# A change to a kernel

A Trainium2 kernel in raw Bass. Each change is traced through the code before it is run; then its result is given, and at the end why.

## The inputs

The reference program's inputs, by name, type and shape:

~~~text
x: float32 [4, 512, 512]
itok_BxS_13_99985: int32 [4, 512]
ctx_2048: float32 [4, 512, 512]
L0_attn_Wq: float32 [512, 512]
L0_attn_Wk: float32 [512, 512]
L0_attn_Wv: float32 [512, 512]
L0_attn_Wo: float32 [512, 512]
L0_ffn_w_gate: float32 [512, 2048]
L0_ffn_w_up: float32 [512, 2048]
L0_ffn_w_down: float32 [2048, 512]
~~~

## The kernel

This version passes the check below. Parts that the changes do not touch are left out, as marked.

~~~python
from contextlib import ExitStack
import concourse.bass as bass
from concourse import mybir
F32 = mybir.dt.float32
F32R = mybir.dt.float32r
BF16 = mybir.dt.bfloat16
F16 = mybir.dt.float16
I32 = mybir.dt.int32
ALU = mybir.AluOpType
ACT = mybir.ActivationFunctionType
AX = mybir.AxisListType
P = 128
HEADS = 16
EPS = 1e-5
NEG = -3.0e38
def wait_apart(eng, passed, waits):
    for sem, value in waits:
        eng.wait_ge(sem, value)
    eng.sem_inc(passed, 1)
def matmul3(pe, out, a, b, steps, first=0, last=None):
    chain = [(k, i, j) for k in range(steps) for i, j in ((0, 0), (0, 1), (1, 0))]
    last = len(chain) if last is None else last
    for n in range(first, last):
# ... lines 24 to 29 stand in the diff
    HD = D // HEADS
    SLOTS = P // HD
    HPT = P // HD
# ... lines 33 to 39 stand in the diff
        def sb(name, shape, dt):
# ... lines 41 to 49 stand in the diff
        v_rest = [sb(f"v_rest{i}", [P, D], F32) for i in range(2)]
        v_tail = sb("v_tail", [P, NB - 1, D], F32)
        probs = [sb(f"probs{i}", [P, T], F32) for i in range(RS_)]
# ... lines 53 to 61 stand in the diff
        rsum = sb("rsum", [P, NB, HEADS], F32)
        c_up = sb("c_up", [P, NB, HEADS], F32)
        n_up = sb("n_up", [P, NB, HEADS], F32)
        den = sb("den", [P, NB, HEADS], F32)
        den2 = sb("den2", [P, NB, HEADS], F32)
        rinv = sb("rinv", [P, NB, HEADS], F32)
        z = [sb(f"z{i}", [P, D], F32) for i in range(2)]
        x1 = [sb(f"x1_{i}", [P, D], F32) for i in range(2)]
        idx = sb("idx", [P, NB], I32)
        s_sc = [sem(f"s_sc{i}") for i in range(2)]
        s_idx = sem("s_idx")
# ... lines 73 to 78 stand in the diff
        s_xh = sem("s_xh")
        s_xl = sem("s_xl")
        s_xres = sem("s_xres")
        s_vp = sem("s_vp")
        s_v0 = sem("s_v0")
        s_vr = sem("s_vr")
        s_v1 = sem("s_v1")
        s_v2 = sem("s_v2")
        s_sf = sem("s_sf")
        s_sfe = sem("s_sfe")
        s_pj = sem("s_pj")
        s_pjh = sem("s_pjh")
        s_pjl = sem("s_pjl")
        s_dw = sem("s_dw")
        s_st = [sem("s_stq"), sem("s_stk")]
        s_S = sem("s_S")
        s_mx = sem("s_mx")
        s_nm = sem("s_nm")
        s_e = sem("s_e")
        s_T = sem("s_T")
        s_hi = sem("s_hi")
        s_lo = sem("s_lo")
# ... lines 101 to 108 stand in the diff
        s_wo = sem("s_wo")
# ... lines 110 to 133 stand in the diff
                    pool.indirect_dma_start(sorted_rows, bass.IndirectOffsetOnAxis(idx[:, r:r + 1], 0),
# ... lines 135 to 173 stand in the diff
                if last == 3 * KT:
                    ins.then_inc(s_pj, 1)
            def scores(b, u):
                m, h, r = units[u]
# ... lines 178 to 202 stand in the diff
                for n, (j, half, part) in enumerate(chain):
# ... lines 204 to 251 stand in the diff
            def split_proj(b, g):
                side = g % 2
                act.wait_ge(s_pj, b * 2 * NM + g + 1)
                act.wait_ge(s_dw, b * 2 * NM * 32 + max(g - 1, 0) * 32)
                act.activation(qk_hl[side][0][:, :], PJ[:, :], ACT.Copy,
                               scale=(scale if side == 0 else 1.0)).then_inc(s_pjh, 1)
            def exps(b, u):
                m, h, r = units[u]
                c = m * HPT + h
# ... lines 261 to 303 stand in the diff
            def split_proj(b, g):
                side = g % 2
                dve.wait_ge(s_pjh, b * 2 * NM + g + 1)
                dve.scalar_tensor_tensor(out=qk_hl[side][1][:, :], in0=PJ[:, :],
                                         scalar=(scale if side == 0 else 1.0),
                                         in1=qk_hl[side][0][:, :].bitcast(F32), op0=ALU.mult,
                                         op1=ALU.subtract).then_inc(s_pjl, 1)
            def maxima(b, u):
# ... lines 312 to 318 stand in the diff
                if r < NB - 1:
                    dve.tensor_scalar(nmax[:, r, c:c + 1], smax[:, r, c:c + 1], 0.0, -1.0, ALU.max,
                                      ALU.mult).then_inc(s_nm, 1)
                else:
                    dve.tensor_scalar(nmax[:, r, c:c + 1], smax[:, r, c:c + 1], -1.0, None,
                                      ALU.mult).then_inc(s_nm, 1)
# ... lines 325 to 407 stand in the diff
        sb = lambda n, shape: ctx.enter_context(nc.sbuf_tensor(f"{name}_{n}", shape, F32))
        self.stats = sb("stats", [P, ring, 6])
        self.mv = sb("mv", [P, ring, 2])
        self.var = sb("var", [P, ring, 1])
        self.r = sb("r", [P, ring, 1])
        self.half = sb("half", [P, 1])
        self.s_half = ctx.enter_context(nc.semaphore(f"{name}_s_half"))
        self.s_passed = [ctx.enter_context(nc.semaphore(f"{name}_s_passed{i}")) for i in range(2)]
        self.s_st = ctx.enter_context(nc.semaphore(f"{name}_s_stats"))
        self.s_mv = ctx.enter_context(nc.semaphore(f"{name}_s_mv"))
        self.s_ve = ctx.enter_context(nc.semaphore(f"{name}_s_ve"))
        self.s_r = ctx.enter_context(nc.semaphore(f"{name}_s_r"))
# ... lines 420 to 429 stand in the diff
    def rstd(self, pool, n, i):
        wait_apart(pool, self.s_passed[1], [(self.s_mv, n + 1)])
        pool.tensor_scalar(self.var[:, i, :], self.mv[:, i, 1:2], EPS, None, ALU.add).then_inc(self.s_ve, 1)
        pool.wait_ge(self.s_ve, n + 1)
        pool.tensor_tensor(self.r[:, i, :], self.var[:, i, :], self.half[:, :], ALU.pow).then_inc(self.s_r, 1)
def setup(nc, w_dram, w_split, ident, D):
    KT = D // P
    wh, wl = w_split
    n_w = len(w_dram)
    with ExitStack() as ctx:
        raw = [ctx.enter_context(nc.sbuf_tensor(f"w_raw{i}", [P, KT, D], F32)) for i in range(n_w)]
        s_w = [ctx.enter_context(nc.semaphore(f"s_w{i}")) for i in range(n_w)]
        s_id = ctx.enter_context(nc.semaphore("s_id"))
        s_wh = ctx.enter_context(nc.semaphore("s_wh"))
# ... lines 444 to 449 left out
        def _(pool):
            pool.memset(ident[:, :], 0.0).then_inc(s_id, 1)
            pool.wait_ge(s_id, 1)
            pool.affine_select(out=ident[:, :], in_=ident[:, :], compare_op=ALU.not_equal, fill=1.0, base=0,
                               pattern=[[-1, P]], channel_multiplier=1).then_inc(s_id, 1)
        @block.scalar
        def _(act):
            for i in range(n_w):
                act.wait_ge(s_w[i], 16)
                act.activation(wh[i][:, :, :], raw[i][:, :, :], ACT.Copy).then_inc(s_wh, 1)
        @block.vector
        def _(dve):
            for i in range(n_w):
                dve.wait_ge(s_wh, i + 1)
                dve.tensor_tensor(wl[i][:, :, :], raw[i][:, :, :], wh[i][:, :, :].bitcast(F32), ALU.subtract)
def route(nc, tok_dram, idx_all, tile_expert, sorted_rows, N, E, VOCAB, D):
# ... lines 466 to 468 left out
    with ExitStack() as ctx:
        def sb(name, shape, dt=F32):
            return ctx.enter_context(nc.sbuf_tensor(name, shape, dt))
# ... lines 472 to 476 left out
        before = sb("before", [P, P], BF16)
# ... lines 478 to 497 left out
        s_c = ctx.enter_context(nc.semaphore("s_rc"))
# ... lines 499 to 504 left out
        def _(sp):
            sp.dma_start(tok[:, :], tok_dram).then_inc(s_tok, 16)
            sp.wait_ge(s_c, 1)
            with sp.Fori(0, NS) as t:
# ... lines 509 to 511 left out
        def _(pool):
            pool.memset(zero[:, :], 0.0).then_inc(s_c, 1)
            pool.memset(ones[:, :], 1.0).then_inc(s_c, 1)
            pool.memset(before[:, :], 1.0).then_inc(s_c, 1)
            pool.iota(tile_i[:, :], [[P, NS]], base=0, channel_multiplier=0).then_inc(s_c, 1)
            pool.wait_ge(s_c, 4)
            pool.affine_select(out=before[:, :], in_=before[:, :], compare_op=ALU.is_gt, fill=0.0, base=0,
                               pattern=[[1, P]], channel_multiplier=-1).then_inc(s_c, 1)
        @block.tensor
        def _(pe):
            pe.wait_ge(s_c, 5)
# ... lines 523 to 528 left out
        def _(dve):
            count = [0]
            def step(ins):
                count[0] += 1
                ins.then_inc(s_v, 1)
                dve.wait_ge(s_v, count[0])
# ... lines 535 to 540 left out
            step(dve.tensor_tensor(onehot[:, :, :], ge[:, 0:E, :], ge[:, 1:E + 1, :], ALU.subtract))
            step(dve.tensor_copy(onehot_bf[:, :, :], onehot[:, :, :]))
            while count[0] < N_ONEHOT:
                step(dve.memset(run[count[0] % 2][:, :, :], 0.0))
# ... lines 545 to 548 left out
            while shift < NT:
                step(dve.tensor_tensor(run[1 - i][:, :, NT:], run[i][:, :, NT:],
                                       run[i][:, :, NT - shift:2 * NT - shift], ALU.add))
                shift, i = 2 * shift, 1 - i
            step(dve.tensor_tensor(rank[:, :, :], run[i][:, :, NT:], total[:, :, :], ALU.subtract))
            step(dve.tensor_tensor(at[:, :, :], inside[:, :, :], rank[:, :, :], ALU.add))
            step(dve.tensor_scalar(n_pad[:, :], run[i][:, :, 2 * NT - 1], float(P - 1), None, ALU.add))
# ... lines 556 to 559 left out
            for e in range(1, E):
                step(dve.tensor_tensor(base[:, e:e + 1], base[:, e - 1:e], rows_f[:, e - 1:e], ALU.add))
            step(dve.tensor_tensor(at2[:, :, :], at[:, :, :], base[:, :].unsqueeze(2).broadcast_to([P, E, NT]),
                                   ALU.add))
            step(dve.tensor_tensor(at[:, :, :], at2[:, :, :], onehot[:, :, :], ALU.mult))
            step(dve.tensor_reduce(pos[:, :], at[:, :, :].rearrange("p e t -> p t e"), AX.X, ALU.add))
# ... lines 566 to 569 left out
            step(dve.tensor_reduce(expert_f[:, :], past[:, :, :].rearrange("p e t -> p t e"), AX.X, ALU.add))
            step(dve.tensor_copy(tile_expert[:, :], expert_f[:, :]))
def experts(nc, big, ident, tile_expert, ctx_t, sorted_rows, out_rows, N, E, D):
    KT = D // P
    NS = N // P + E - 1
    m_hl = [b[:, 0:E * KT * D].rearrange("p (e k n) -> p e k n", e=E, k=KT) for b in big]
    src = sorted_rows.rearrange("(t p) d -> t p d", p=P)
    dst = out_rows.rearrange("(t p) d -> t p d", p=P)
    with ExitStack() as ctx:
        def sb(name, shape, dt=F32):
            return ctx.enter_context(nc.sbuf_tensor(name, shape, dt))
        def sem(name):
            return ctx.enter_context(nc.semaphore(name))
        raw = [sb(f"m_raw{i}", [P, KT, D]) for i in range(2)]
        rows = [sb(f"rows{i}", [P, D]) for i in range(2)]
        xt = [[sb(f"xt_{h}{i}", [P, KT, P], F32R) for i in range(2)] for h in ("hi", "lo")]
        sg = [sb(f"sg{i}", [P, D]) for i in range(2)]
        gu = [sb(f"gu{i}", [P, D]) for i in range(2)]
        gt = [[sb(f"gt_{h}{i}", [P, KT, P], F32R) for i in range(2)] for h in ("hi", "lo")]
        y = [sb(f"y{i}", [P, D]) for i in range(2)]
        bank = [ctx.enter_context(nc.psum_tensor(f"e_bank{i}", [P, 512], F32)) for i in range(8)]
        XB, UB, GB, YB = bank[0:2], bank[2:4], bank[4:6], bank[6:8]
# ... lines 592 to 594 left out
        s_xT, s_xh, s_xl = sem("s_xT"), sem("s_xTh"), sem("s_xTl")
# ... lines 596 to 635 left out
        def _(pe):
            def x_transposes(n, i):
                pe.wait_ge(s_rows[i], (n - i) * 8 + 16)
                pe.wait_ge(s_xl, n - 1 if not isinstance(n, int) or n > 1 else 0)
                for k in range(KT):
                    ins = pe.transpose(XB[i][:, k * P:(k + 1) * P], rows[i][:, k * P:(k + 1) * P], ident[:, :])
                ins.then_inc(s_xT, 1)
            def gu_transposes(n, i):
# ... lines 644 to 646 left out
                for k in range(KT):
                    ins = pe.transpose(GB[i][:, k * P:(k + 1) * P], gu[i][:, k * P:(k + 1) * P], ident[:, :])
                ins.then_inc(s_gT, 1)
# ... lines 650 to 653 left out
            def step(n, i, where):
                pe.wait_ge(s_ml, E)
                pe.wait_ge(s_xl, n + 1)
# ... lines 657 to 674 left out
        def _(act):
            for e in range(E):
                act.wait_ge(s_raw[e % 2], 16 * (e // 2 + 1))
                act.activation(m_hl[0][:, e, :, :], raw[e % 2][:, :, :], ACT.Copy).then_inc(s_mh, 1)
            def x_hi(n, i):
# ... lines 680 to 682 left out
                act.activation(xt[0][i][:, :, :].rearrange("p k t -> p (k t)"), XB[i][:, :],
                               ACT.Copy).then_inc(s_xh, 1)
            def step(n, i, where):
# ... lines 686 to 696 left out
                act.activation(gt[0][i][:, :, :].rearrange("p k t -> p (k t)"), GB[i][:, :],
                               ACT.Copy).then_inc(s_gh, 1)
# ... lines 699 to 707 left out
        def _(dve):
# ... lines 709 to 712 left out
            def lo(dst_hl, banks, i, s_in, s_out, n):
                dve.wait_ge(s_in, n + 1)
                dve.tensor_tensor(dst_hl[1][i][:, :, :].rearrange("p k t -> p (k t)"), banks[i][:, :],
                                  dst_hl[0][i][:, :, :].rearrange("p k t -> p (k t)").bitcast(F32),
                                  ALU.subtract).then_inc(s_out, 1)
# ... lines 718 to 727 left out
def norm_and_turn(nc, big, x2, ident, idx_all, x1_rows, expert_rows, N, D):
    KT = D // P
    NT = N // P
    G = 4
    xt = [b[:, 0:KT * N].rearrange("p (k n) -> p k n", k=KT) for b in big]
    with ExitStack() as ctx:
        def sb(name, shape, dt=F32):
            return ctx.enter_context(nc.sbuf_tensor(name, shape, dt))
        def sem(name):
            return ctx.enter_context(nc.semaphore(name))
        x1 = [sb(f"x1r{i}", [P, D]) for i in range(G)]
# ... lines 739 to 742 left out
        ln = LayerNorm(nc, ctx, "ln2", D)
        bank = [ctx.enter_context(nc.psum_tensor(f"n_bank{i}", [P, 512], F32)) for i in range(4)]
        s_x1 = [sem(f"s_x1r{i}") for i in range(G)]
        s_yg = [sem(f"s_yg{i}") for i in range(G)]
        s_idx, s_x2 = sem("s_idx2"), sem("s_x2")
        s_z = [sem(f"s_z2_{i}") for i in range(G)]
# ... lines 749 to 773 left out
        def _(dve):
            def lo(c, r):
                dve.wait_ge(s_th, c * G + r + 1)
                t = xt[1][:, :, bass.ds((c * G + r) * P, P)]
                h = xt[0][:, :, bass.ds((c * G + r) * P, P)].bitcast(F32)
                dve.tensor_tensor(t, bank[r][:, :].rearrange("p (k t) -> p k t", k=KT), h,
                                  ALU.subtract).then_inc(s_tl[r], 1)
# ... lines 781 to 792 left out
        def _(pe):
            with pe.Fori(0, NT // G) as c:
                for r in range(G):
                    pe.wait_ge(s_x2, c * G + r + 1)
                    pe.wait_ge(s_tl[r], c)
                    for k in range(KT):
                        ins = pe.transpose(bank[r][:, k * P:(k + 1) * P],
# ... lines 800 to 810 left out
def ffn(nc, big, x2, gate, up, down, out_rows, N, D, I):
    KT = D // P
    J = 4
    TW = 512
    RW = TW // P
    CH = J * P
# ... lines 817 to 822 left out
    with ExitStack() as ctx:
        def sb(name, shape, dt=F32):
            return ctx.enter_context(nc.sbuf_tensor(name, shape, dt))
        def sem(name):
            return ctx.enter_context(nc.semaphore(name))
        w_raw = [sb(f"fw_raw{i}", [P, D]) for i in range(RING)]
        wg = [sb(f"wg_{h}", [P, J, KT, P], F32R) for h in ("hi", "lo")]
        wu = [sb(f"wu_{h}", [P, J, KT, P], F32R) for h in ("hi", "lo")]
        wd = [sb(f"wd_{h}", [P, J, D], F32R) for h in ("hi", "lo")]
# ... lines 832 to 836 left out
        hs = [sb(f"hs_{x}", [P, J, TW], F32R) for x in ("hi", "lo")]
        ln = LayerNorm(nc, ctx, "ln3", D)
        bank = [ctx.enter_context(nc.psum_tensor(f"f_bank{i}", [P, 512], F32)) for i in range(8)]
        GB, UB, YB = bank[0:2], bank[2:4], bank[4:8]
# ... lines 841 to 845 left out
        s_x3, s_out = sem("s_x3"), sem("s_fout")
# ... lines 847 to 965 left out
        def _(dve):
# ... lines 967 to 993 left out
            def choose(c, r):
# ... lines 995 to 1007 left out
                for j, (op, least) in enumerate(((ALU.is_ge, 1.5), (ALU.is_ge, 0.5), (ALU.is_le, 0.5),
                                                 (ALU.is_le, 1.5))):
                    ins = dve.scalar_tensor_tensor(out=hr[:, j, :], in0=wins[:, j, :], scalar=least,
# ... lines 1011 to 1057 left out
def build(nc, x, x_t, tok, ctx_t, wq, wk, wv, wo, gate, up, down, out):
    B, T, D = x.shape
# ... lines 1060 to 1063 left out
    KT = D // P
# ... lines 1065 to 1071 left out
    with ExitStack() as ctx:
        def sb(name, shape, dt):
            return ctx.enter_context(nc.sbuf_tensor(name, shape, dt))
        ident = sb("ident", [P, P], F32)
# ... lines 1076 to 1078 left out
        with ExitStack() as wctx:
            w_split = [[wctx.enter_context(nc.sbuf_tensor(f"w{n}_{h}", [P, KT, D], F32R)) for n in "qkvo"]
# ... lines 1081 to 1085 left out
        big = [sb(f"big_{h}", [P, max(E * KT * D, KT * N)], F32R) for h in ("hi", "lo")]
# ... lines 1087 to 1122 left out
~~~

## The check

Each version is built for the chip and then run in the instruction-level simulator with its race detector on. The run must end, and the outputs must be finite and agree with the reference within bounds. A version can fail by a data race, a semaphore race, a deadlock, NaN or inf, wrong values, a read of memory that it has not written, or a refusal by the build. The simulator fills memory that was never written with NaN and refuses most reads of bytes that still belong to an earlier tile.

## Change 1, to the kernel above

~~~diff
--- before.py
+++ after.py
@@ -24,6 +24,7 @@
         k, i, j = chain[n]
         ins = pe.matmul(out, a(k, i), b(k, j), start=(n == 0), stop=(n == len(chain) - 1))
     return ins
+CFG = dict(ahead=(2, 1, -1, -1, -2), rings=(3, 3), t3=False, order=(3, 2, 1, 0))
 def attention(nc, w_split, ident, idx_all, x_t, x_rows, x1_rows, sorted_rows, scratch, B, T, D):
     KT = D // P
     NB = T // P
@@ -33,7 +34,8 @@
     NM = D // P
     UPM = HPT * NB
     UPB = NM * UPM
-    RS_, PR = 3, 3
+    AHEAD_S, AHEAD_MAX, AHEAD_HI, AHEAD_LO, AHEAD_V = CFG["ahead"]
+    RS_, PR = CFG["rings"]
     scale = 1.0 / float(T) ** 0.5
     wh, wl = w_split
     with ExitStack() as ctx:
@@ -41,9 +43,10 @@
             return ctx.enter_context(nc.sbuf_tensor(name, shape, dt))
         def sem(name):
             return ctx.enter_context(nc.semaphore(name))
-        x_raw = sb("x_raw", [P, KT, T], F32)
+        x_raw = sb("x_raw", [P, KT * T], F32)
+        x_turned = x_raw[:, :].rearrange("p (k t) -> p k t", k=KT)
+        x_res = x_raw[:, :].rearrange("p (r d) -> p r d", r=NB)
         x_hl = [sb("x_hi", [P, KT, T], F32R), sb("x_lo", [P, KT, T], F32R)]
-        x_res = sb("x_res", [P, NB, D], F32)
         qk_hl = [[sb(f"{n}_{h}", [P, T], F32R) for h in ("hi", "lo")] for n in "qk"]
         stack = [[sb(f"{n}_stack{i}", [P, HPT, T], F32R) for i in range(2)] for n in "qk"]
         v3 = sb("v3", [P, NB, 3, D], BF16)
@@ -53,9 +56,10 @@
         pt_hi = [sb(f"pt_hi{i}", [P, T], F16) for i in range(PR)]
         pt_lo = [sb(f"pt_lo{i}", [P, T], F16) for i in range(PR)]
         o_raw = sb("o_raw", [P, NB, HEADS, HD], F32)
-        o_tmp = sb("o_tmp", [P, NB - 1, HEADS, HD], F32)
+        o_tmp = [sb(f"o_tmp{i}", [P, NB - 1, HPT, HD], F32) for i in range(2)]
         ot_hl = [[sb(f"ot_{h}{i}", [P, KT, P], F32R) for i in range(2)] for h in ("hi", "lo")]
         mask = sb("mask", [P, T], F32)
+        minus_one = sb("minus_one", [P, 1], F32)
         ones_bf = sb("ones_bf", [P, P], BF16)
         smax = sb("smax", [P, NB, HEADS], F32)
         nmax = sb("nmax", [P, NB, HEADS], F32)
@@ -73,6 +77,8 @@
         ln = LayerNorm(nc, ctx, "ln1", D)
         bank = [ctx.enter_context(nc.psum_tensor(f"bank{i}", [P, 512], F32)) for i in range(8)]
         S, TP, OB, PJ = bank[0:3], bank[3:5], bank[5:7], bank[7]
+        VB, SF, OT, WB = bank[0:4], bank[0:3], bank[5:7], (bank[4], bank[7])
+        SR, TR, OR = len(S), len(TP), len(OB)
         s_const = sem("s_const")
         s_passed, s_passed_sp = sem("s_passed"), sem("s_passed_sp")
         s_xraw = sem("s_xraw")
@@ -101,8 +107,8 @@
         s_pv = sem("s_pv")
         s_oe = sem("s_oe")
         s_c = sem("s_c")
-        s_t = sem("s_t")
-        s_on = sem("s_on")
+        s_t = [sem("s_t_pool"), sem("s_t_dve")]
+        s_on = [sem("s_on_pool"), sem("s_on_dve")]
         s_ot = sem("s_ot")
         s_oth = sem("s_oth")
         s_otl = sem("s_otl")
@@ -110,24 +116,61 @@
         s_z = sem("s_z")
         s_x1 = sem("s_x1")
         s_x1d = [sem(f"s_x1d{i}") for i in range(2)]
-        units = [(u // UPM, (u // NB) % HPT, NB - 1 - u % NB) for u in range(UPB)]
+        units = [(u // UPM, (u // NB) % HPT, CFG['order'][u % NB]) for u in range(UPB)]
+        starts = {2: (0, 3), 3: (4, 3), 4: (12, 2), 5: (18, 2), 6: (26, 2), 7: (32, 2), 8: (46, 2), 9: (52, 2)}
+        pieces = {}
+        for g, (first, n) in starts.items():
+            for i in range(0, 3 * KT, n):
+                pieces[first + i // n] = (g, i, i + n)
+        split_at = {first + 3 * KT // n: g for g, (first, n) in starts.items()}
+        x_split_at = {39 + 2 * k: k for k in range(KT)}
         def cols(r):
             return (r + 1) * P
+        def norm_heads(eng, side, b, m):
+            per_batch = (NM - 1, 1)[side]
+            n = (b * per_batch + (m if side == 0 else 0)) * 6
+            hs = slice(m * HPT, (m + 1) * HPT)
+            count = [0]
+            def link(ins):
+                count[0] += 1
+                ins.then_inc(s_t[side], 1)
+                eng.wait_ge(s_t[side], n + count[0])
+            eng.wait_ge(s_e, b * UPB + (m + 1) * UPM)
+            eng.wait_ge(s_c, b * NM + m + 1)
+            eng.wait_ge(s_oe, b * NM + m + 1)
+            link(eng.tensor_tensor(den[:, :, hs], c_up[:, :, hs], n_up[:, :, hs], ALU.mult))
+            link(eng.tensor_tensor(den2[:, :, hs], den[:, :, hs], rsum[:, :, hs], ALU.add))
+            if side == 0:
+                link(eng.tensor_tensor(rinv[:, :, hs], den2[:, :, hs],
+                                       minus_one[:, :].unsqueeze(2).broadcast_to([P, NB, HPT]), ALU.pow))
+            else:
+                link(eng.reciprocal(rinv[:, :, hs], den2[:, :, hs]))
+            link(eng.tensor_tensor(o_tmp[side][:, :, :, :],
+                                   v_tail[:, :, m * P:(m + 1) * P].rearrange("p r (h d) -> p r h d", h=HPT),
+                                   c_up[:, 0:NB - 1, hs].unsqueeze(3).broadcast_to([P, NB - 1, HPT, HD]), ALU.mult))
+            link(eng.tensor_tensor(o_raw[:, 0:NB - 1, hs, :], o_raw[:, 0:NB - 1, hs, :], o_tmp[side][:, :, :, :],
+                                   ALU.add))
+            ins = eng.tensor_tensor(o_raw[:, :, hs, :], o_raw[:, :, hs, :],
+                                    rinv[:, :, hs].unsqueeze(3).broadcast_to([P, NB, HPT, HD]), ALU.mult)
+            ins.then_inc(s_on[side], 1)
         block = ctx.enter_context(nc.Block())
         @block.gpsimd
         def _(pool):
             pool.memset(mask[:, :], 1.0).then_inc(s_const, 1)
             ln.start(pool)
             pool.memset(ones_bf[:, :], 1.0).then_inc(s_const, 1)
+            pool.memset(minus_one[:, :], -1.0).then_inc(s_const, 1)
             for r in range(NB):
                 pool.memset(n_up[:, r, :], float((NB - 1 - r) * P)).then_inc(s_const, 1)
-            pool.wait_ge(s_const, 2 + NB)
+            pool.wait_ge(s_const, 3 + NB)
             pool.affine_select(out=mask[:, T - P:T], in_=mask[:, T - P:T], compare_op=ALU.is_ge, fill=0.0,
                                base=0, pattern=[[-1, P]], channel_multiplier=1).then_inc(s_const, 1)
             with pool.Fori(0, B) as b:
                 for i in range(2):
                     pool.wait_ge(s_sc[i], b * (NB // 2) * 16)
                 pool.tensor_copy(idx[:, :], idx_all[:, bass.ds(b * NB, NB)]).then_inc(s_idx, 1)
+                for m in range(NM - 1):
+                    norm_heads(pool, 0, b, m)
                 for r in range(NB):
                     ln.rstd(pool, b * NB + r, r)
                     wait_apart(pool, ln.s_passed[1], [(s_x1, b * NB + r + 1)] + [(s_idx, b + 1)] * (r == 0))
@@ -135,39 +178,53 @@
                                             x1[r % 2][:, :], None).then_inc(s_sc[r % 2], 16)
             for i in range(2):
                 pool.wait_ge(s_sc[i], B * (NB // 2) * 16)
-        NCONST = 3 + NB
+        NCONST = 4 + NB
         @block.sync
         def _(sp):
-            with sp.Fori(0, B) as b:
-                sp.wait_ge(s_xl, b * KT)
-                sp.dma_start(x_raw[:, :, :], x_t[b]).then_inc(s_xraw, 16)
-                for g in range(2 * NM):
-                    m, side = g // 2, g % 2
-                    hd = scratch[side]
-                    sp.wait_ge(s_pjh, b * 2 * NM + g + 1)
-                    sp.dma_start(hd[0], qk_hl[side][0][:, :].bitcast(F32)).then_inc(s_dw, 16)
-                    sp.wait_ge(s_pjl, b * 2 * NM + g + 1)
-                    sp.dma_start(hd[1], qk_hl[side][1][:, :].bitcast(F32)).then_inc(s_dw, 16)
-                    wait_apart(sp, s_passed_sp, [(s_dw, (b * 2 * NM + g + 1) * 32)])
-                    sp.wait_ge(s_S, b * UPB + max(m - 1, 0) * UPM)
-                    order = (0, 1, 0, 1) if side == 0 else (0, 0, 1, 1)
-                    for slot, half in enumerate(order):
-                        sp.dma_start(stack[side][m % 2][slot * HD:(slot + 1) * HD, :, :].bitcast(F32),
-                                     hd[half].rearrange("(h r) t -> r h t", r=HD)).then_inc(s_st[side], 16)
-                    if g == 1:
-                        sp.wait_ge(s_z, b * NB)
-                        sp.dma_start(x_res[:, :, :], x_rows[b]).then_inc(s_xres, 16)
+            def stack_up(b, g):
+                m, side = g // 2, g % 2
+                hd = scratch[side]
+                sp.wait_ge(s_pjh, b * 2 * NM + g + 1)
+                sp.dma_start(hd[0], qk_hl[side][0][:, :].bitcast(F32)).then_inc(s_dw, 16)
+                sp.wait_ge(s_pjl, b * 2 * NM + g + 1)
+                sp.dma_start(hd[1], qk_hl[side][1][:, :].bitcast(F32)).then_inc(s_dw, 16)
+                wait_apart(sp, s_passed_sp, [(s_dw, (b * 2 * NM + g + 1) * 32)])
+                sp.wait_ge(s_S, b * UPB + max(m - 1, 0) * UPM)
+                order = (0, 1, 0, 1) if side == 0 else (0, 0, 1, 1)
+                for slot, half in enumerate(order):
+                    sp.dma_start(stack[side][m % 2][slot * HD:(slot + 1) * HD, :, :].bitcast(F32),
+                                 hd[half].rearrange("(h r) t -> r h t", r=HD)).then_inc(s_st[side], 16)
+            def batch(b, more):
+                if more:
+                    sp.wait_ge(s_z, b * NB)
+                    sp.dma_start(x_turned, x_t[b + 1]).then_inc(s_xraw, 16)
+                for g in range(2, 2 * NM):
+                    stack_up(b, g)
+                sp.wait_ge(s_xl, (b + 1 + more) * KT)
+                if not more:
+                    sp.wait_ge(s_z, b * NB)
+                sp.dma_start(x_res, x_rows[b]).then_inc(s_xres, 16)
+                if more:
+                    stack_up(b, 2 * NM)
+                    stack_up(b, 2 * NM + 1)
                 for r in range(NB):
                     sp.wait_ge(s_x1, b * NB + r + 1)
                     sp.dma_start(x1_rows[b][:, r, :], x1[r % 2][:, :]).then_inc(s_x1d[r % 2], 16)
+            sp.dma_start(x_turned, x_t[0]).then_inc(s_xraw, 16)
+            stack_up(0, 0)
+            stack_up(0, 1)
+            with sp.Fori(0, B - 1) as b:
+                batch(b, True)
+            batch(B - 1, False)
             for i in range(2):
                 sp.wait_ge(s_x1d[i], B * NB // 2 * 16)
         @block.tensor
         def _(pe):
             pe.wait_ge(s_const, NCONST)
             def project(b, g, first, last):
-                m, side = g // 2, g % 2
+                m, side = g // 2 % NM, g % 2
                 if first == 0:
+                    pe.wait_ge(s_xl, (b + 1 + g // (2 * NM)) * KT)
                     pe.wait_ge(s_pjl, b * 2 * NM + g)
                 ins = matmul3(pe, PJ[:, :], lambda k, i: (wh, wl)[i][side][:, k, m * P:(m + 1) * P],
                               lambda k, j: x_hl[j][:, k, :], KT, first, last)
@@ -178,25 +235,25 @@
                 if u % UPM == 0:
                     for side in range(2):
                         pe.wait_ge(s_st[side], (b * NM + m + 1) * 16 * SLOTS)
-                if u >= 3:
-                    pe.wait_ge(s_e, b * UPB + u - 2)
-                pe.matmul(S[u % 3][:, 0:cols(r)], stack[0][m % 2][:, h, r * P:(r + 1) * P],
+                if u >= SR:
+                    pe.wait_ge(s_e, b * UPB + u - SR + 1)
+                pe.matmul(S[u % SR][:, 0:cols(r)], stack[0][m % 2][:, h, r * P:(r + 1) * P],
                           stack[1][m % 2][:, h, 0:cols(r)], start=True, stop=True).then_inc(s_S, 1)
             def transposes(b, u):
                 _, _, r = units[u]
                 pe.wait_ge(s_e, b * UPB + u + 1)
-                if u >= 2:
-                    pe.wait_ge(s_lo, b * UPB + u - 1)
+                if u >= TR:
+                    pe.wait_ge(s_lo, b * UPB + u - TR + 1)
                 for j in range(r + 1):
-                    ins = pe.transpose(TP[u % 2][:, j * P:(j + 1) * P], probs[u % RS_][:, j * P:(j + 1) * P],
+                    ins = pe.transpose(TP[u % TR][:, j * P:(j + 1) * P], probs[u % RS_][:, j * P:(j + 1) * P],
                                        ident[:, :])
                 ins.then_inc(s_T, 1)
             def values(b, u):
                 m, h, r = units[u]
-                if u % UPM == 0 and m >= 2:
-                    pe.wait_ge(s_oe, b * NM + m - 1)
+                if u % UPM == 0 and m >= OR:
+                    pe.wait_ge(s_oe, b * NM + m - OR + 1)
                 pe.wait_ge(s_lo, b * UPB + u + 1)
-                out = OB[m % 2][:, (h * NB + r) * HD:(h * NB + r + 1) * HD]
+                out = OB[m % OR][:, (h * NB + r) * HD:(h * NB + r + 1) * HD]
                 c = (m * HPT + h) * HD
                 chain = [(j, half, part) for j in range(r + 1)
                          for half, part in ((0, 0), (0, 1), (0, 2), (1, 0), (1, 1))]
@@ -204,48 +261,65 @@
                     p = (pt_hi, pt_lo)[half][u % PR][:, j * P:(j + 1) * P]
                     ins = pe.matmul(out, p, v3[:, j, part, c:c + HD], start=(n == 0), stop=(n == len(chain) - 1))
                 ins.then_inc(s_pv, 1)
-            with pe.Fori(0, B) as b:
-                pe.wait_ge(s_xl, (b + 1) * KT)
-                for j in range(NB):
-                    matmul3(pe, bank[j][:, :], lambda k, i: x_hl[i][:, k, j * P:(j + 1) * P],
-                            lambda k, i: (wh, wl)[i][2][:, k, :], KT).then_inc(s_vp, 1)
-                project(b, 0, 0, 3 * KT)
+            def v_product(j):
+                matmul3(pe, VB[j][:, :], lambda k, i: x_hl[i][:, k, j * P:(j + 1) * P],
+                        lambda k, i: (wh, wl)[i][2][:, k, :], KT).then_inc(s_vp, 1)
+            def v_sums(b):
+                pe.wait_ge(s_v2, (b + 1) * NB)
                 for n in range(NB - 1):
-                    j = NB - 1 - n
-                    if n == 0:
-                        pe.wait_ge(s_z, b * NB)
-                        pe.wait_ge(s_v2, (b + 1) * NB)
                     for part in range(3):
-                        ins = pe.matmul(bank[4 + n][:, :], ones_bf[:, :], v3[:, j, part, :],
+                        ins = pe.matmul(SF[n][:, :], ones_bf[:, :], v3[:, NB - 1 - n, part, :],
                                         start=(part == 0), stop=(part == 2))
                     ins.then_inc(s_sf, 1)
-                project(b, 1, 0, 3 * KT)
+            def turn_heads(b, r):
+                if r == 0:
+                    pe.wait_ge(s_on[0], (b + 1) * (NM - 1))
+                    pe.wait_ge(s_on[1], b + 1)
+                if r >= 2:
+                    pe.wait_ge(s_otl, b * NB + r - 1)
+                for k in range(KT):
+                    ins = pe.transpose(OT[r % 2][:, k * P:(k + 1) * P],
+                                       o_raw[:, r, k * HPT:(k + 1) * HPT, :].rearrange("p h d -> p (h d)"),
+                                       ident[:, :])
+                ins.then_inc(s_ot, 1)
+            def out_product(b, r):
+                pe.wait_ge(s_otl, b * NB + r + 1)
+                if r >= 2:
+                    pe.wait_ge(s_z, b * NB + r - 1)
+                matmul3(pe, WB[r % 2][:, :], lambda k, i: ot_hl[i][r % 2][:, k, :],
+                        lambda k, i: (wh, wl)[i][3][:, k, :], KT).then_inc(s_wo, 1)
+            def batch(b, more):
                 pe.wait_ge(s_sfe, (b + 1) * (NB - 1))
-                for u in range(-2, UPB + 2):
-                    if u + 2 < UPB:
-                        scores(b, u + 2)
+                for u in range(-AHEAD_S, UPB - AHEAD_V):
+                    if u + AHEAD_S < UPB:
+                        scores(b, u + AHEAD_S)
+                    if u == 0:
+                        pe.wait_ge(s_z, b * NB)
                     if 0 <= u < UPB:
                         transposes(b, u)
-                    if u >= 2:
-                        values(b, u - 2)
-                    if u >= 0 and u // UPM + 1 < NM:
-                        s, m = u % UPM, u // UPM + 1
-                        if s < 4:
-                            project(b, 2 * m, 3 * s, 3 * s + 3)
-                        elif 5 <= s < 9:
-                            project(b, 2 * m + 1, 3 * s - 15, 3 * s - 12)
-                for r in range(NB + 1):
-                    if r < NB:
-                        pe.wait_ge(s_on, b * NB + r + 1)
-                        for k in range(KT):
-                            ins = pe.transpose(bank[r][:, k * P:(k + 1) * P],
-                                               o_raw[:, r, k * HPT:(k + 1) * HPT, :].rearrange("p h d -> p (h d)"),
-                                               ident[:, :])
-                        ins.then_inc(s_ot, 1)
-                    if r >= 1:
-                        pe.wait_ge(s_otl, b * NB + r)
-                        matmul3(pe, bank[3 + r][:, :], lambda k, i: ot_hl[i][(r - 1) % 2][:, k, :],
-                                lambda k, i: (wh, wl)[i][3][:, k, :], KT).then_inc(s_wo, 1)
+                    if u in pieces and (more or pieces[u][0] < 2 * NM):
+                        project(b, *pieces[u])
+                    if u + AHEAD_V >= 0:
+                        values(b, u + AHEAD_V)
+                if more:
+                    for j in range(NB):
+                        v_product(j)
+                turn_heads(b, 0)
+                turn_heads(b, 1)
+                if more:
+                    v_sums(b + 1)
+                for r in range(NB):
+                    out_product(b, r)
+                    if r + 2 < NB:
+                        turn_heads(b, r + 2)
+            project(0, 0, 0, 3 * KT)
+            project(0, 1, 0, 3 * KT)
+            for j in range(NB):
+                v_product(j)
+            v_sums(0)
+            with pe.Fori(0, B - 1) as b:
+                batch(b, True)
+            batch(B - 1, False)
         @block.scalar
         def _(act):
             act.wait_ge(s_const, NCONST)
@@ -261,43 +335,60 @@
                 act.wait_ge(s_nm, b * UPB + u + 1)
                 if u >= RS_:
                     act.wait_ge(s_T, b * UPB + u - RS_ + 1)
-                act.activation(probs[u % RS_][:, 0:cols(r)], S[u % 3][:, 0:cols(r)], ACT.Exp,
+                act.activation(probs[u % RS_][:, 0:cols(r)], S[u % SR][:, 0:cols(r)], ACT.Exp,
                                bias=nmax[:, r, c:c + 1], accum_out=rsum[:, r, c:c + 1]).then_inc(s_e, 1)
             def hi(b, u):
                 _, _, r = units[u]
                 act.wait_ge(s_T, b * UPB + u + 1)
                 if u >= PR:
                     act.wait_ge(s_pv, b * UPB + u - PR + 1)
-                act.activation(pt_hi[u % PR][:, 0:cols(r)], TP[u % 2][:, 0:cols(r)], ACT.Copy).then_inc(s_hi, 1)
-            with act.Fori(0, B) as b:
+                act.activation(pt_hi[u % PR][:, 0:cols(r)], TP[u % TR][:, 0:cols(r)], ACT.Copy).then_inc(s_hi, 1)
+            def x_split(b, k):
                 act.wait_ge(s_xraw, (b + 1) * 16)
-                for k in range(KT):
-                    act.activation(x_hl[0][:, k, :], x_raw[:, k, :], ACT.Copy).then_inc(s_xh, 1)
-                for j in range(NB):
-                    act.wait_ge(s_vp, b * NB + j + 1)
-                    act.activation(v3[:, j, 0, :], bank[j][:, :], ACT.Copy).then_inc(s_v0, 1)
-                    act.wait_ge(s_vr, b * NB + j + 1)
-                    act.activation(v3[:, j, 1, :], v_rest[j % 2][:, :], ACT.Copy).then_inc(s_v1, 1)
-                split_proj(b, 0)
-                split_proj(b, 1)
-                for u in range(UPB + 1):
+                act.activation(x_hl[0][:, k, :], x_turned[:, k, :], ACT.Copy).then_inc(s_xh, 1)
+            def v_split(b, j):
+                act.wait_ge(s_vp, b * NB + j + 1)
+                act.activation(v3[:, j, 0, :], VB[j][:, :], ACT.Copy).then_inc(s_v0, 1)
+                act.wait_ge(s_vr, b * NB + j + 1)
+                act.activation(v3[:, j, 1, :], v_rest[j % 2][:, :], ACT.Copy).then_inc(s_v1, 1)
+            def above(b, m):
+                act.wait_ge(s_nm, b * UPB + (m + 1) * UPM)
+                act.activation(c_up[:, :, m * HPT:(m + 1) * HPT], nmax[:, :, m * HPT:(m + 1) * HPT],
+                               ACT.Exp).then_inc(s_c, 1)
+            def batch(b, more):
+                for u in range(UPB - AHEAD_HI):
                     if u < UPB:
                         exps(b, u)
-                    if u >= 1:
-                        hi(b, u - 1)
-                    if u // UPM + 1 < NM:
-                        if u % UPM == 4:
-                            split_proj(b, 2 * (u // UPM + 1))
-                        elif u % UPM == 9:
-                            split_proj(b, 2 * (u // UPM + 1) + 1)
-                act.wait_ge(s_nm, (b + 1) * UPB)
-                act.activation(c_up[:, :, :], nmax[:, :, :], ACT.Exp).then_inc(s_c, 1)
+                    if u + AHEAD_HI >= 0:
+                        hi(b, u + AHEAD_HI)
+                    if u in split_at and (more or split_at[u] < 2 * NM):
+                        split_proj(b, split_at[u])
+                    if more and u in x_split_at:
+                        if x_split_at[u] == 0:
+                            act.wait_ge(s_pj, (b + 1) * 2 * NM)
+                        x_split(b + 1, x_split_at[u])
+                    if u % UPM == 1 and UPM < u < UPB:
+                        above(b, u // UPM - 1)
+                above(b, NM - 1)
+                if more:
+                    act.wait_ge(s_pv, (b + 1) * UPB)
+                    for j in range(NB):
+                        v_split(b + 1, j)
                 for r in range(NB):
                     act.wait_ge(s_ot, b * NB + r + 1)
                     if r >= 2:
                         act.wait_ge(s_wo, b * NB + r - 1)
-                    act.activation(ot_hl[0][r % 2][:, :, :].rearrange("p k t -> p (k t)"), bank[r][:, :],
+                    act.activation(ot_hl[0][r % 2][:, :, :].rearrange("p k t -> p (k t)"), OT[r % 2][:, :],
                                    ACT.Copy).then_inc(s_oth, 1)
+            for k in range(KT):
+                x_split(0, k)
+            split_proj(0, 0)
+            split_proj(0, 1)
+            for j in range(NB):
+                v_split(0, j)
+            with act.Fori(0, B - 1) as b:
+                batch(b, True)
+            batch(B - 1, False)
         @block.vector
         def _(dve):
             dve.wait_ge(s_const, NCONST)
@@ -312,7 +403,7 @@
                 m, h, r = units[u]
                 c = m * HPT + h
                 wait_apart(dve, s_passed, [(s_S, b * UPB + u + 1)])
-                dve.tensor_tensor_reduce(out=S[u % 3][:, 0:cols(r)], in0=S[u % 3][:, 0:cols(r)],
+                dve.tensor_tensor_reduce(out=S[u % SR][:, 0:cols(r)], in0=S[u % SR][:, 0:cols(r)],
                                          in1=mask[:, T - cols(r):T], scale=1.0, scalar=NEG, op0=ALU.mult,
                                          op1=ALU.max, accum_out=smax[:, r, c:c + 1]).then_inc(s_mx, 1)
                 dve.wait_ge(s_mx, b * UPB + u + 1)
@@ -325,83 +416,86 @@
             def lo(b, u):
                 _, _, r = units[u]
                 dve.wait_ge(s_hi, b * UPB + u + 1)
-                dve.tensor_tensor(pt_lo[u % PR][:, 0:cols(r)], TP[u % 2][:, 0:cols(r)],
+                dve.tensor_tensor(pt_lo[u % PR][:, 0:cols(r)], TP[u % TR][:, 0:cols(r)],
                                   pt_hi[u % PR][:, 0:cols(r)], ALU.subtract).then_inc(s_lo, 1)
             def copy_out(b, m):
                 dve.wait_ge(s_pv, b * UPB + (m + 1) * UPM)
                 dve.tensor_copy(o_raw[:, :, m * HPT:(m + 1) * HPT, :].rearrange("p r h d -> p h r d"),
-                                OB[m % 2][:, :].rearrange("p (h r d) -> p h r d", h=HPT, r=NB)).then_inc(s_oe, 1)
-            def link(ins, b, n):
-                ins.then_inc(s_t, 1)
-                dve.wait_ge(s_t, b * CH + n)
-            CH = 5
-            with dve.Fori(0, B) as b:
-                for k in range(KT):
-                    dve.wait_ge(s_xh, b * KT + k + 1)
-                    dve.tensor_tensor(x_hl[1][:, k, :], x_raw[:, k, :], x_hl[0][:, k, :].bitcast(F32),
-                                      ALU.subtract).then_inc(s_xl, 1)
-                for j in range(NB):
-                    dve.wait_ge(s_v0, b * NB + j + 1)
-                    dve.tensor_tensor(v_rest[j % 2][:, :], bank[j][:, :], v3[:, j, 0, :],
-                                      ALU.subtract).then_inc(s_vr, 1)
-                    dve.wait_ge(s_v1, b * NB + j + 1)
-                    dve.tensor_tensor(v3[:, j, 2, :], v_rest[j % 2][:, :], v3[:, j, 1, :],
-                                      ALU.subtract).then_inc(s_v2, 1)
-                split_proj(b, 0)
+                                OB[m % OR][:, :].rearrange("p (h r d) -> p h r d", h=HPT, r=NB)).then_inc(s_oe, 1)
+            def x_split(b, k):
+                dve.wait_ge(s_xh, b * KT + k + 1)
+                dve.tensor_tensor(x_hl[1][:, k, :], x_turned[:, k, :], x_hl[0][:, k, :].bitcast(F32),
+                                  ALU.subtract).then_inc(s_xl, 1)
+            def v_split(b, j):
+                dve.wait_ge(s_v0, b * NB + j + 1)
+                dve.tensor_tensor(v_rest[j % 2][:, :], VB[j][:, :], v3[:, j, 0, :], ALU.subtract).then_inc(s_vr, 1)
+                dve.wait_ge(s_v1, b * NB + j + 1)
+                dve.tensor_tensor(v3[:, j, 2, :], v_rest[j % 2][:, :], v3[:, j, 1, :],
+                                  ALU.subtract).then_inc(s_v2, 1)
+            def v_above(b):
                 for n in range(NB - 1):
                     r = NB - 2 - n
                     dve.wait_ge(s_sf, b * (NB - 1) + n + 1)
                     if n == 0:
-                        dve.tensor_copy(v_tail[:, r, :], bank[4 + n][:, :]).then_inc(s_sfe, 1)
+                        dve.tensor_copy(v_tail[:, r, :], SF[n][:, :]).then_inc(s_sfe, 1)
                     else:
                         dve.wait_ge(s_sfe, b * (NB - 1) + n)
-                        dve.tensor_tensor(v_tail[:, r, :], bank[4 + n][:, :], v_tail[:, r + 1, :],
+                        dve.tensor_tensor(v_tail[:, r, :], SF[n][:, :], v_tail[:, r + 1, :],
                                           ALU.add).then_inc(s_sfe, 1)
-                split_proj(b, 1)
-                for u in range(-1, UPB + 1):
-                    if u + 1 < UPB:
-                        maxima(b, u + 1)
-                    if u >= 1:
-                        lo(b, u - 1)
-                    if u >= 0 and u // UPM + 1 < NM:
-                        if u % UPM == 4:
-                            split_proj(b, 2 * (u // UPM + 1))
-                        elif u % UPM == 9:
-                            split_proj(b, 2 * (u // UPM + 1) + 1)
-                    if u % UPM == 5 and u >= UPM:
+            def turned_lo(b, r):
+                dve.wait_ge(s_oth, b * NB + r + 1)
+                if r >= 2:
+                    dve.wait_ge(s_wo, b * NB + r - 1)
+                dve.tensor_tensor(ot_hl[1][r % 2][:, :, :].rearrange("p k t -> p (k t)"), OT[r % 2][:, :],
+                                  ot_hl[0][r % 2][:, :, :].rearrange("p k t -> p (k t)").bitcast(F32),
+                                  ALU.subtract).then_inc(s_otl, 1)
+            def add_x(b, r):
+                dve.wait_ge(s_wo, b * NB + r + 1)
+                dve.wait_ge(s_xres, (b + 1) * 16)
+                dve.tensor_tensor(z[r % 2][:, :], WB[r % 2][:, :], x_res[:, r, :], ALU.add).then_inc(s_z, 1)
+                ln.statistics(dve, z[r % 2], s_z, b * NB + r + 1, b * NB + r, r)
+            def norm_rows(b, r):
+                dve.wait_ge(s_x1d[r % 2], (b * (NB // 2) + r // 2) * 16)
+                dve.wait_ge(s_sc[r % 2], (b * (NB // 2) + r // 2) * 16)
+                ln.scale(dve, z[r % 2], x1[r % 2], b * NB + r, r, s_x1)
+            def batch(b, more):
+                for u in range(-AHEAD_MAX, UPB - AHEAD_LO):
+                    if u + AHEAD_MAX < UPB:
+                        maxima(b, u + AHEAD_MAX)
+                    if u + AHEAD_LO >= 0:
+                        lo(b, u + AHEAD_LO)
+                    if u in split_at and (more or split_at[u] < 2 * NM):
+                        split_proj(b, split_at[u])
+                    if more and u in x_split_at:
+                        x_split(b + 1, x_split_at[u])
+                    if u % UPM == 1 - AHEAD_V and UPM <= u < UPB:
                         copy_out(b, u // UPM - 1)
-                dve.wait_ge(s_c, b + 1)
-                dve.wait_ge(s_e, (b + 1) * UPB)
-                link(dve.tensor_tensor(den[:, :, :], c_up[:, :, :], n_up[:, :, :], ALU.mult), b, 1)
-                link(dve.tensor_tensor(den2[:, :, :], den[:, :, :], rsum[:, :, :], ALU.add), b, 2)
-                link(dve.reciprocal(rinv[:, :, :], den2[:, :, :]), b, 3)
-                up = c_up[:, 0:NB - 1, :].unsqueeze(3).broadcast_to([P, NB - 1, HEADS, HD])
-                link(dve.tensor_tensor(o_tmp[:, :, :, :], v_tail[:, :, :].rearrange("p r (h d) -> p r h d", h=HEADS),
-                                       up, ALU.mult), b, 4)
                 copy_out(b, NM - 1)
-                dve.wait_ge(s_oe, (b + 1) * NM)
-                link(dve.tensor_tensor(o_raw[:, 0:NB - 1, :, :], o_raw[:, 0:NB - 1, :, :], o_tmp[:, :, :, :],
-                                       ALU.add), b, 5)
+                norm_heads(dve, 1, b, NM - 1)
+                if more:
+                    for j in range(NB):
+                        v_split(b + 1, j)
+                turned_lo(b, 0)
+                turned_lo(b, 1)
+                if more:
+                    v_above(b + 1)
                 for r in range(NB):
-                    dve.tensor_tensor(o_raw[:, r, :, :], o_raw[:, r, :, :],
-                                      rinv[:, r, :].unsqueeze(2).broadcast_to([P, HEADS, HD]), ALU.mult).then_inc(s_on, 1)
-                for r in range(NB + 1):
-                    if r < NB:
-                        dve.wait_ge(s_oth, b * NB + r + 1)
-                        if r >= 2:
-                            dve.wait_ge(s_wo, b * NB + r - 1)
-                        dve.tensor_tensor(ot_hl[1][r % 2][:, :, :].rearrange("p k t -> p (k t)"), bank[r][:, :],
-                                          ot_hl[0][r % 2][:, :, :].rearrange("p k t -> p (k t)").bitcast(F32),
-                                          ALU.subtract).then_inc(s_otl, 1)
+                    add_x(b, r)
+                    if r + 2 < NB:
+                        turned_lo(b, r + 2)
                     if r >= 1:
-                        q = r - 1
-                        dve.wait_ge(s_wo, b * NB + q + 1)
-                        dve.wait_ge(s_xres, (b + 1) * 16)
-                        dve.wait_ge(s_x1d[q % 2], (b * (NB // 2) + q // 2) * 16)
-                        dve.wait_ge(s_sc[q % 2], (b * (NB // 2) + q // 2) * 16)
-                        dve.tensor_tensor(z[q % 2][:, :], bank[4 + q][:, :], x_res[:, q, :],
-                                          ALU.add).then_inc(s_z, 1)
-                        ln.norm(dve, z[q % 2], x1[q % 2], s_z, b * NB + q + 1, b * NB + q, q, s_x1)
+                        norm_rows(b, r - 1)
+                norm_rows(b, NB - 1)
+            for k in range(KT):
+                x_split(0, k)
+            split_proj(0, 0)
+            split_proj(0, 1)
+            for j in range(NB):
+                v_split(0, j)
+            v_above(0)
+            with dve.Fori(0, B - 1) as b:
+                batch(b, True)
+            batch(B - 1, False)
 class LayerNorm:
     def __init__(self, nc, ctx, name, D, ring=4):
         self.D = D
@@ -420,10 +514,14 @@
     def start(self, pool):
         pool.memset(self.half[:, :], -0.5).then_inc(self.s_half, 1)
     def norm(self, dve, z, out, s_z, z_count, n, i, s_out):
+        self.statistics(dve, z, s_z, z_count, n, i)
+        self.scale(dve, z, out, n, i, s_out)
+    def statistics(self, dve, z, s_z, z_count, n, i):
         dve.wait_ge(s_z, z_count)
         dve.bn_stats(self.stats[:, i, :], z[:, :]).then_inc(self.s_st, 1)
         wait_apart(dve, self.s_passed[0], [(self.s_st, n + 1)])
         dve.bn_aggr(self.mv[:, i, :], self.stats[:, i, :]).then_inc(self.s_mv, 1)
+    def scale(self, dve, z, out, n, i, s_out):
         dve.wait_ge(self.s_r, n + 1)
         dve.tensor_scalar(out[:, :], z[:, :], self.mv[:, i, 0:1], self.r[:, i, :], ALU.subtract,
                           ALU.mult).then_inc(s_out, 1)
~~~

### Trace

1. Hunks in order.
 - `CFG` is new; `RS_, PR` stay 3, 3, and the `AHEAD_*` values are 2, 1, -1, -1, -2.
 - `x_raw` becomes one flat buffer viewed as `x_turned` and `x_res`; the separate `x_res` goes.
 - `o_tmp` becomes two smaller buffers; `minus_one` is new.
 - The banks get names: VB 0-3, SF 0-2, OT 5-6, WB (4, 7).
 - `s_t` and `s_on` become pairs, one for Pool and one for Vector.
 - `pieces`, `split_at` and `x_split_at` schedule the projections, those of the next batch included.
 - `norm_heads` is new, on Pool for m = 0..2 and on Vector for m = 3.
 - The SP, PE, ACT and DVE bodies become `batch(b, more)` with a prologue and a peeled last batch.
 - `LayerNorm.norm` splits into `statistics` and `scale`.

2. Shapes. An output matmul fills one 512-column bank, so D = 512, KT = 4, HD = 32, HPT = 4, NM = 4. `OB` holds HPT * NB * HD = 512 columns, so NB = 4 and T = 512. UPM = 16, UPB = 64. SBUF shrinks: `x_res` frees 8192 bytes per partition, and `o_tmp` goes from 6144 to 2 * 1536. `minus_one` adds little, so no space sum is needed.

3. Can the x_raw aliasing overwrite live data? Before the first trip, SP runs `stack_up(0, 1)`, which waits on `s_pjl`. That split follows a projection that waited `s_xl` >= 4, so the x_t[0] reads are over when x_t[1] loads. Later loads wait `s_z` >= b*4, after the last `add_x` read. The x_res load waits `s_xl` >= (b+1+more)*4, after both halves of the next batch's split. `x_split(b+1, 0)` waits `s_pj` >= (b+1)*8 before it overwrites x_hi, and g = 7 is the last reader of the old x_hl. Both views are ordered.

4. Do the projection pieces line up? g=2 uses u 0..3 and is split at 4; g=3 uses 4..7, split at 8; g=4 uses 12..17, split at 18; g=5 uses 18..23, split at 24; g=6 uses 26..31, split at 32; g=7 uses 32..37, split at 38; g=8 uses 46..51, split at 52; g=9 uses 52..57, split at 58. x splits fall at 39, 41, 43, 45. At u=46 PE scores unit 48 and then waits `s_xl` for g=8, which DVE supplies at u=45. DVE already issued `maxima(46)` in that iteration, so ACT can reach unit 46. At u=52 project g=9 waits for the DVE split of g=8, which needs only T(51) and exps(52). No cycle appears here.

5. Are the stack buffers and their counts sound? For g=8, m=4, and the wait is `s_S` >= b*64 + 48, after the last read of stack 0 by m=2. g=2 of the next batch waits (b+1)*64, after the m=3 reads. The `s_st` wait for m=3 is passed at PE u=46 before the first piece of g=8, so later DMA increments cannot fill it.

6. Bank reuse at the batch end: `v_product` writes banks 0-3 after `transposes(63)` waited for all exps and `values(63)` for all `s_lo`. SF follows `s_v2`. Bank 7 in `out_product(b, 1)` follows `s_otl`, raised by Vector after its split of PJ, and Vector is a strict FIFO. The next batch's S writes follow `s_sfe`; TP and PJ follow the `s_z` wait at u=0. `v_tail` for b+1 is written after `s_sf`, and PE issued those matmuls after waiting both `s_on` semaphores. These places are ordered.

7. Now the chain in `norm_heads`. The base is `n = (b * per_batch + (m if side == 0 else 0)) * 6`, and `link` does `ins.then_inc(s_t[side], 1)` followed by `eng.wait_ge(s_t[side], n + count[0])`. How many increments does one call make? The linked instructions are den, den2, rinv (one branch or the other), the o_tmp product, and the o_raw add. That is five. The sixth instruction, the multiply by rinv, is not linked: it has `ins.then_inc(s_on[side], 1)`. So a call adds 5 to `s_t[side]` while its base assumes 6. The removed code had `CH = 5` for the same five links.

8. By hand on Pool, b=0. Call m=0: n=0, waits 1, 2, 3, 4, 5, each met; `s_t[0]` ends at 5 and `s_on[0]` is 1. Call m=1: n=6. Its entry waits (`s_e` >= 32, `s_c` >= 2, `s_oe` >= 2) are supplied by loops that do not need Pool. The den multiply raises `s_t[0]` to 6, and the wait asks n+1 = 7. Does anything else raise `s_t[0]`? It appears only in `link`, and the next increment stands behind this wait on the same queue. Pool stops for ever.

9. What follows: PE in `turn_heads(0, 0)` waits `s_on[0]` >= 3, which stays at 1. ACT then stops on `s_ot` and Vector on `s_oth`. SP stops on `s_x1`. Vector's side has the same error: at b=1, n=6 and its first link would ask 7 with 6 present. It is never reached.

10. Could an earlier failure come first? The Pool operands of `norm_heads` are all in SBUF: c_up, n_up, den, den2, rsum, rinv, minus_one, v_tail, o_tmp and o_raw. Pool never touches PSUM here. `ALU.pow` on Pool is already used in `rstd`. `minus_one` is written before `NCONST` = 4 + NB is met: 3 memsets plus NB plus the select, with Pool's own wait at 3 + NB. Pool's c_up slice is written by `above`, guarded by `s_c`; rsum by `s_e`; o_raw by `s_oe`. v_tail is ready through PE's `s_sfe` wait before the scores. The `LayerNorm` split keeps its waits: `scale` waits `s_r`, and z[r % 2] is scaled before `add_x(r + 2)`.

11. Weighing: the only fault found is the stride of 6 against five increments. It holds on every schedule, in the first batch, at the second Pool call. No race or build refusal was found ahead of it. The forecast is a hang with Pool waiting for `s_t[0]` >= 7 at 6.

Verdict before the run: it deadlocks (chance of passing: 2 in 100).

### Result

The version deadlocked.

~~~text
DeadlockException: Deadlock detected!
simulate(): machine quiescent with 8 timeline(s) still parked — deadlock:
  Core 0: PL waits for an instruction of its own.
  The program has branches, so an instruction said to be still to come may never run.
  Core 0: PL is stuck at I-305 (TensorTensor, kernel.py:142): s_t_pool (Sem151) is 6 and must be >= 7. PL I-265 (TensorTensor, kernel.py:141) adds 1 on each pass of its loop, and PL is stuck in that loop at I-305; 14 more instructions would add to it.
  Core 0: PE is stuck at I-2422 (EventSemaphore, just before kernel.py:281): s_on_pool (Sem153) is 1 and must be >= 3. PL I-289 (TensorTensor, kernel.py:153) adds 1 on each pass of its loop, and PL is stuck in that loop at I-305; 2 more instructions would add to it.
  Core 0: ACT is stuck at I-4621 (Activation, kernel.py:381): s_ot (Sem155) is 0 and must be >= 1. PE I-2426 (Matmult, kernel.py:281) would add 1, but comes 4 instructions after I-2422, where PE is stuck; 7 more instructions would add to it.
  Core 0: DVE is stuck at I-5787 (TensorTensor, kernel.py:449): s_oth (Sem156) is 0 and must be >= 1. ACT I-4621 (Activation, kernel.py:381) would add 1, but ACT is stuck at it; 7 more instructions would add to it.
  Core 0: SP is stuck at I-588 (DMACopy, kernel.py:212): s_x1 (Sem160) is 0 and must be >= 1. DVE I-5839 (TensorScalarPtr, kernel.py:526) would add 1, but comes 28 instructions after I-5787, where DVE is stuck; 7 more instructions would add
~~~

## Trying a fix

Trace steps 7 and 8 found it. PL's line gives `s_t_pool` 6 against 7: the call's base is 6, but each call's five `link` calls add only 5. The lines of PE, ACT, DVE and SP follow from it; SP's is cut. Vector shares the faulty base.

~~~diff
--- before.py
+++ after.py
@@ -129,5 +129,5 @@
         def norm_heads(eng, side, b, m):
             per_batch = (NM - 1, 1)[side]
-            n = (b * per_batch + (m if side == 0 else 0)) * 6
+            n = (b * per_batch + (m if side == 0 else 0)) * 5
             hs = slice(m * HPT, (m + 1) * HPT)
             count = [0]
~~~

With base 5, Pool's waits run 1 to 5, 6 to 10, 11 to 15, then on from 15 in the next batch; Vector's run on from 5 per batch. The final multiply needs no link, because `s_on` guards its reader. Nothing in SBUF grows. The remaining risk is a race or a wrong value in the batch tail or the second batch, which the hang hid; the printed waits there look ordered. Chance of passing: 88 in 100.

The patched version failed with a data race.

~~~text
RaceCondition: Single-core race (core 0)
WRITE(z0) without proper synchronization with prior op READ(z0) which is DVE instruction #359, but this WRITE is only synchronized with DVE instructions through #356.
Prior Instruction I-5839 : DVE TensorScalarPtr wait:S[ln1_s_r]>=R[DVE_tmp_5784] out=[dt.float32@x1_0_set:[[512, 128], [1, 512]]] in=[dt.float32@z0_set:[[512, 128], [1, 512]], dt.float32@ln1_mv_set:[[8, 128], [1, 1]], dt.float32@ln1_r_set:[[4, 128], [1, 1]]] op0=AluOpType.subtract reverse0=False op1=AluOpType.mult reverse1=False apply_transpose=False is_tensor_scalar_addr=False is_scalar_tensor_tensor=False is_tensor_tensor_scan=False negate_second_output=False  update:S[s_x1]++1
[cut]
~~~

### A second try, on top of the first

The run passed the first patch's count; the first fault is gone and a race that it hid now shows. In the message, the prior reader of `z0` is DVE #359, I-5839, the scale into `x1_0`; DVE is known finished only through #356. By the printed order `norm_rows(b, 0)` reads `z[0]` and `add_x(b, 2)` then overwrites it, waiting only for `s_wo` and `s_xres`. The removed code waited for `s_x1d` and `s_sc` before the `z` write; change 1 moved both behind it, into `norm_rows`. The repair must wait for the scale of row r - 2, whose `s_x1` count is b * NB + r - 1. Row 3 needs it too. Rows 0 and 1 are covered: SP waits for every earlier batch's `s_x1` before the load behind `s_xres`. The message is cut after the prior instruction.

~~~diff
--- before.py
+++ after.py
@@ -453,4 +453,6 @@
                 dve.wait_ge(s_wo, b * NB + r + 1)
                 dve.wait_ge(s_xres, (b + 1) * 16)
+                if r >= 2:
+                    dve.wait_ge(s_x1, b * NB + r - 1)
                 dve.tensor_tensor(z[r % 2][:, :], WB[r % 2][:, :], x_res[:, r, :], ALU.add).then_inc(s_z, 1)
                 ln.statistics(dve, z[r % 2], s_z, b * NB + r + 1, b * NB + r, r)
~~~

At `add_x(b, 2)` the wait asks 4b + 1, raised by `norm_rows(b, 0)`; at `add_x(b, 3)` it asks 4b + 2, raised by `norm_rows(b, 1)`. Both stand earlier on the Vector queue, so no deadlock arises, and later `s_x1` increments follow the wait. The other reused buffers of Vector, Pool and Scalar have printed waits in between. A fault in the last batch or a later stage remains possible. Chance of passing: 87 in 100.

The patched version passed the check.

The run confirms both patches together; the version was not run on a chip, and no run tested row 3's wait alone. The added wait cures the race: `add_x(b, 2)` and `add_x(b, 3)` now start after the scale that reads the same `z` has finished. The first try's "the printed waits there look ordered" was false for `z`. The change's structure stays.

## Why change 1 failed

A call's base in a chained count must advance by the increments that one call makes. The rule comes from the code: `link` raises `s_t[side]`, while the last multiply raises `s_on[side]`. Before the change, `CH = 5` matched its five links per batch. With `* 5`, each wait again names the link just issued.

The runs showed a second fault. Issue order on one queue is not completion: on Vector, a later instruction may overwrite a buffer only after a wait or an explicit drain that covers its last reader. Before the change, the `s_x1d` wait stood before the `z` write. SP raises `s_x1d` by a DMA that it issues only after the `s_x1` of the scale, so the wait covered row r - 2. Once it moved into `norm_rows`, it guarded only the write of `x1`. The `s_x1` wait restores the order directly.

A chip would hang on the first fault too, since the Trainium skill, in "Debugging Trainium Hangs", names an unsatisfiable semaphore wait as a cause of hangs.

The trace in hindsight. The forecast of a deadlock was right. Steps 7 and 8 decided it. Step 9's stops of PE, ACT, DVE and SP match too; its Vector count, 6 against 7 at b=1, recounts correctly but was not run.

Step 4 is false in "which needs only T(51) and exps(52)": DVE first issues `maxima(53)` in that iteration, which needs `scores(53)`. PE issues that at u=51, so there is still no cycle.

Step 10 closed the reuse of `z` on issue order: "z[r % 2] is scaled before `add_x(r + 2)`". The first run stopped before any `add_x` and could not show this. The run of the first patch did, with a race on `z0`, and the patched version passes with an `s_x1` wait there. Step 11's "the only fault found" therefore left one behind. D = 512 in step 2 was inferred.

To carry over. When a chained semaphore helper is split into repeated calls, count the increments that one call really makes, leaving out an instruction that signals another semaphore, and test the base of the second call against that total. When waits move with a split function, check which buffer's reuse each of them guarded in its old place.
